# A change to a kernel

A Trainium2 kernel in raw Bass for eight cores. Each change is traced through the code before it is run; then its result is given, and at the end why.

## The inputs

From the reference program:

~~~python
kernel_name = 'mk_decoder_preln_d1_seqx_r2_6950f6'
~~~

The reference program's inputs, by name, type and shape, before any split over the cores:

~~~text
x: float32 [16, 100, 512]
ctx_1024: float32 [16, 722, 512]
L0_attn_qkv_w: float32 [1536, 512]
L0_attn_qkv_b: float32 [1536]
L0_attn_out_w: float32 [512, 512]
L0_attn_out_b: float32 [512]
L0_attn_decay_alpha: float32 [16]
L0_xattn_W_qkv: float32 [512, 1536]
L0_xattn_W_proj: float32 [512, 512]
L0_xattn_b_proj: float32 [512]
L0_ffn_router_w: float32 [16, 512]
L0_ffn_router_b: float32 [16]
L0_ffn_expert_w: float32 [16, 512, 512]
~~~

## The kernel

This version passes the check below. Parts that the changes do not touch are left out, as marked.

~~~python
from contextlib import ExitStack
import concourse.bass as bass
from concourse import mybir
F32 = mybir.dt.float32
F16 = mybir.dt.float16
ALU = mybir.AluOpType
ACT = mybir.ActivationFunctionType
AX = mybir.AxisListType
P = 128
NCORES = 8
B, T, D = 16, 100, 512
LB = B // NCORES
NTK = LB * T
S = 722
H, HD = 16, 32
E = 16
KD = D // P
HB = P // HD
NC = -(-S // P)
CS = [min(P, S - c * P) for c in range(NC)]
SH = S // 2
VW = 2 * HD + 1
NU = LB * KD
NSTEP = NU * NC
SROWS = 3 * HD
PADQ = P - T
WS = 64.0
# ... lines 28 to 33 left out
NRAW = 4
ESLOTS = 8
BANKS = 8
WARM_UP = 20
IDLE_PRODUCTS = 5
PIECES = [("qkv", 0, KD), ("qkv", 1, KD), ("qkv", 2, KD), ("ctx0", 0, KD // 2), ("ctx0", 1, KD // 2), ("xqkv", 1, KD),
          ("xqkv", 2, KD), ("wo", 0, KD), ("xqkv", 0, KD), ("ctx1", 0, KD // 2), ("expert", 0, KD), ("ctx1", 1, KD // 2),
          ("wp", 0, KD)]
PIECES += [("expert", e, KD) for e in range(1, E)]
CHUNKS = [(i, kd) for i, (_, _, n) in enumerate(PIECES) for kd in range(n)]
PIECE = {(name, k): i for i, (name, k, _) in enumerate(PIECES)}
def chunks_to(piece):
# ... lines 46 to 58 stand in the diff
    ("M4", 1, [("K", 5, 0)]),
    ((0, 0), 2, [("K", 5, 1), ("V", 1, 0), ("K", 6, 0), ("K", 6, 1), ("K", 7, 0), ("K", 7, 1)]),
    ((2, 0), 3, [("V", 1, 1), ("V", 1, 2), ("V", 1, 3), ("V", 1, 4), ("V", 1, 5)]), ((4, 3), KD, [("X", 0)]),
    (TURN_AT, 1, [("T", 0)]), (ROUTE_AT, 1, [("R", 0)]), ((6, 1), 2, [("E", 0), ("E", 1), ("E", 2)]),
    ((7, 1), 1, [("G", 0), ("I", 0)]), ((7, 3), 2, [("E", 3)]),
]
FILL_AT = {}
for _point, _units in (
        ("F1", [("K", 0, 0), ("K", 0, 1)]), ("F2", [("K", 1, 0)]), ("F3", [("K", 1, 1)]), ("F4", [("V", 0, 0)]),
        ("F5", [("V", 0, 1)]), ("F6", [("V", 0, 2)]), ("F7", [("V", 0, 3)]), ("F8", [("V", 0, 4), ("K", 2, 0)]),
        ("F9", [("K", 2, 1)]), ("F10", [("K", 3, 0), ("K", 3, 1), ("V", 0, 5)])):
    FILL_AT[_point] = [(unit, 0, 1) for unit in _units]
for _first, _parts, _units in DEALT:
    _i = POINTS.index(_first)
    for _k, _unit in enumerate(_units):
# ... lines 74 to 81 stand in the diff
    for _unit, _part, _parts in _units:
        if _part == _parts - 1:
            _at = (POINTS + ["tail1"])[POINTS.index(_point) + 1] if _point in POINTS else _point
            EVACUATE_AT.setdefault(_at, []).append(_unit)
FILL = [unit for units in FILL_AT.values() for unit, part, _ in units if part == 0]
FILL_NO = {unit: i for i, unit in enumerate(FILL)}
TURNED = [u for u in FILL if u[0] in "KVT"]
LATER = [u for u in FILL if u[0] != "E"]
SPLIT_AT, SPLIT_LO_AT = {}, {}
# ... lines 91 to 107 stand in the diff
        stack.enter_context(nc.sbuf_tensor("slab", [P, room], mybir.dt.uint8))
        cursor = [base]
        def at(name, shape, dt):
            n = mybir.dt.size(dt)
            for s in shape[1:]:
                n *= s
            t = nc.alloc_sbuf_tensor_at(name, shape, dt, offset=cursor[0])
            cursor[0] += -(-n // 32) * 32
            assert cursor[0] <= base + room, (name, cursor[0] - base - room)
            return t
        def pair(name, shape):
            return at(name + "_hi", shape, F16), at(name + "_lo", shape, F16)
        def ring(name, n, shape, dt):
            return [at(f"{name}{i}", shape, dt) for i in range(n)]
        def sem(name):
            return stack.enter_context(nc.semaphore(name))
        ident = at("ident", [P, P], F32)
        rows_place = cursor[0]
        rows = at("rows", [T, 3 * D + E], F32)
        vb_row, ob_row, pb_row = (rows[:, i * D:(i + 1) * D] for i in range(3))
        rb_row = rows[:, 3 * D:3 * D + E]
        decay_row = at("decay_row", [T, H], F32)
        qkb_col = at("qkb_col", [P, 2 * KD], F32)
        X = at("X", [T, LB, D], F32)
        xn = ring("xn", LB, [T, D], F32)
# ... lines 133 to 136 left out
        router_raw = at("router_raw", [P, KD, E], F32)
        rT_hi, rT_lo = pair("rT", [P, KD, E])
        eps_col = at("eps_col", [P, 1], F32)
        stats, mv = at("stats", [T, LB, 6], F32), at("mv", [T, LB, 2], F32)
        log_var, rstd, shift = (at(n, [T, LB], F32) for n in ("log_var", "rstd", "shift"))
        softplus = at("softplus", [T, 3, H], F32)
        sm_max, sm_sum = ring("sm_max", LB, [T, H], F32), ring("sm_sum", LB, [T, H], F32)
        negm = at("negm", [T, LB * H], F16)
        ident16 = at("ident16", [T, T], F16)
        att2 = ring("att2", 2, [T, HB, HD], F32)
        av_hi, av_lo = at("av_hi", [T, HB, HD], F32), at("av_lo", [T, HB, HD], F32)
        rden = at("rden", [T, HB], F32)
        lg, rep = (at(n, [T, LB, E + 2], F32) for n in ("lg", "rep"))
# ... lines 150 to 156 stand in the diff
        end, cursor[0] = cursor[0], rows_place
        ew_hi = at("ew0_hi", [P, KD, D], F16)
        assert cursor[0] <= rows_place + 2 * D * 4
        cursor[0] = end
        ew[0] = ew_hi, at("ew0_lo", [P, KD, D], F16)
        first = cursor[0]
        wqkv_hi, wqkv_lo = pair("wqkv", [P, 3, KD, D])
# ... lines 164 to 167 left out
        gateB = at("gateB", [P, E, NTK], F32)
# ... lines 169 to 171 left out
        plain = ring("plain", 2, [P, KD, T], F32)
# ... lines 173 to 175 left out
        for i, old in enumerate(("wx0", "ctx0", "wx1", "VA0", "wx2")):
# ... lines 177 to 179 left out
            if old == "VA0":
                plain += [at(f"plain{k}", [P, KD, T], F32) for k in (2, 3)]
# ... lines 182 to 184 left out
            elif old == "VA0":
                VA[0] = at("VA0", [P, NC, H, VW], F16)
# ... lines 187 to 201 left out
        QS = at("QS", [SROWS + 1, HB, KD, NTK], F16)
# ... lines 203 to 212 left out
        probs = ring("probs", LB, [T, KD, HB * T], F32)
        pT = ring("pT", LB, [T, KD, HB * T], F32)
        decay_bias = at("decay_bias", [T, KD, HB * T], F32)
        V1 = ring("V1", LB, [T, D], F32)
        neg_dist = at("neg_dist", [T, T], F32)
        cursor[0] = max(cursor[0], end)
        psum = stack.enter_context(nc.psum_tensor("psum", [P, BANKS, 512], F32))
        x_ld, ident_ld, rows_ld, qkb_ld, dist_ld, router_ld = (
            sem(f"{n}_ld") for n in ("x", "ident", "rows", "qkb", "dist", "router"))
        decay_ld = sem("decay_ld")
        first_ld = sem("first_ld")
        raw_ld = [sem(f"raw_ld{i}") for i in range(NRAW)]
        split_hi, split_lo, split_lo_pool, router_split = (
            sem(n) for n in ("split_hi", "split_lo", "split_lo_pool", "router_split"))
        zeros_set, eps_set, kbd_set, pad_set, ident_set = (
            sem(f"{n}_set") for n in ("zeros", "eps", "kbd", "pad", "ident"))
        sp_dve, sp_act, decay_set = sem("sp_dve"), sem("sp_act"), sem("decay_set")
        class Norm:
            def __init__(self, n):
                self.bn, self.var, self.log, self.rec, self.shift, self.xn, self.tr, self.hi, self.lo, self.bias = (
                    sem(f"ln{n}_{s}") for s in ("bn", "var", "log", "rec", "shift", "xn", "tr", "hi", "lo", "bias"))
        ln1, ln2, ln3 = Norm(1), Norm(2), Norm(3)
        ln1_xn1, k_ev, k_ev2 = sem("ln1_xn1"), sem("k_ev"), sem("k_ev2")
        qk_mm, qk_ev, v_mm, v_ev = sem("qk_mm"), sem("qk_ev"), sem("v_mm"), sem("v_ev")
        s1_mm, s1_t, s1_max, s1_exp, s1_rec, s1_nrm = (
            sem(f"s1_{n}") for n in ("mm", "t", "max", "exp", "rec", "nrm"))
        pT_tr, pT_ev, o1_mm, o1_hi, o1_lo = sem("pT_tr"), sem("pT_ev"), sem("o1_mm"), sem("o1_hi"), sem("o1_lo")
        out_mm, res1, q_mm, q_hi, q_lo = sem("out_mm"), sem("res1"), sem("q_mm"), sem("q_hi"), sem("q_lo")
        fill_mm, fill_hi, fill_free, plain_ev = sem("fill_mm"), sem("fill_hi"), sem("fill_free"), sem("plain_ev")
        ones_ld, qs_ld = sem("ones_ld"), [sem(f"qs_ld{i}") for i in range(2)]
        ks_ld = [sem(f"ks_ld{u}") for u in range(NU)]
        max_mm, max_rd, max_tr, max_ev = sem("max_mm"), sem("max_rd"), sem("max_tr"), sem("max_ev")
# ... lines 245 to 251 stand in the diff
        TOP_STEPS = 16
        def need(eng, s, v):
            if v > 0:
                eng.wait_ge(s, v)
        def filled(eng, unit):
            if unit[0] == "E":
                eng.wait_ge(plain_ev, unit[1] + 1)
            else:
                eng.wait_ge(fill_free, LATER.index(unit) + 1)
# ... lines 261 to 268 left out
        def expert_read(eng, e):
            if e < NH:
                eng.wait_ge(half_mm, e + 1)
            else:
                eng.wait_ge(e_mm, e - NH + 1)
        def add_no(e, b=None):
            return b * NH + e if e < NH else (LB - 1) * NH + e
# ... lines 276 to 299 left out
        def split_place_free(eng, piece):
            name, k, _ = PIECES[piece]
# ... lines 302 to 316 left out
            elif name == "expert":
                last = {2: [("K", KD - 1, 1), ("V", 0, NC - 1)], 3: [("K", NU - 1, 1)], 5: [("V", LB - 1, NC - 1)],
                        6: [("K", NU - 1, 1), ("V", LB - 1, NC - 1)]}[k]
                eng.wait_ge(fill_mm, max(FILL_NO[unit] for unit in last) + 1)
# ... lines 321 to 326 left out
        def bank(i, n=P, cols=512):
            return psum[0:n, i, 0:cols]
        def blocks(i, n=P, k=KD, width=P):
            return psum[0:n, i, 0:k * width].rearrange("p (k w) -> p k w", w=width)
        def tokens(b):
            return slice(b * T, b * T + T)
# ... lines 333 to 343 left out
        def _(sp):
            def load(piece):
# ... lines 346 to 353 left out
                sp.dma_start(raw_of(piece), src).then_inc(raw_ld[piece % NRAW], 16)
            sp.dma_start(X[:], x_in).then_inc(x_ld, 16)
            first, halves = raw_of(0), (slice(0, KD // 2), slice(KD // 2, KD))
            sp.dma_start(first[:, halves[0], :], qkv_w[0][:, halves[0], :]).then_inc(first_ld, 16)
            sp.dma_start(ident[:], ident_in).then_inc(ident_ld, 16)
            sp.dma_start(first[:, halves[1], :], qkv_w[0][:, halves[1], :]).then_inc(raw_ld[0], 16)
            sp.dma_start(decay_row[:], decay).then_inc(decay_ld, 16)
            sp.dma_start(neg_dist[:], dist_in).then_inc(dist_ld, 16)
            load(1)
            sp.dma_start(qkb_col[:], qk_bias).then_inc(qkb_ld, 16)
            load(2)
            sp.dma_start(rows[:], row_bias).then_inc(rows_ld, 16)
            sp.dma_start(router_raw[:], router_w).then_inc(router_ld, 16)
            for piece in range(3, PIECE["wp", 0] + 1):
                load(piece)
            def stack_queries(i):
                f = (slice(0, 1), slice(1, KD))[i]
                sp.wait_ge(q_lo, f.stop)
                for r, part in enumerate((qx_hi, qx_lo, qx_hi)):
                    sp.dma_start(QS[HD * r:HD * r + HD, :, f, :], part[:, f, :]).then_inc(qs_ld[i], 16)
            def stack_keys(u):
                filled(sp, ("K", u, 1))
                if u >= 4:
                    sp.wait_ge(st_mm, (u - 3) * NC)
                for r, part in enumerate((k_hi, k_hi, k_lo)):
                    sp.dma_start(KS[u // 2 % 2][HD * r:HD * r + HD, :, u % 2:u % 2 + 1, :],
                                 part[:, u % 4:u % 4 + 1, :]).then_inc(ks_ld[u], 16)
            sp.wait_ge(o1_mm, LB)
            for p in range(2):
                sp.dma_start(KS[p][SROWS:SROWS + 1, :, :, :], ones_in).then_inc(ones_ld, 16)
            stack_keys(0)
            stack_keys(1)
            stack_queries(0)
            stack_queries(1)
            stack_keys(2)
            stack_keys(3)
            nxt = [PIECE["expert", 1]]
            def load_next():
# ... lines 392 to 413 stand in the diff
                sp.wait_ge(e_add, add_no(E - 1) + 1 + half)
                ks = slice(half * KD // 2, (half + 1) * KD // 2)
                sp.dma_start(y_out[:, ks, :], acc[:, ks, :]).then_inc(y_st, 16)
            sp.wait_ge(y_st, 32)
        @block.gpsimd
        def _(pool):
# ... lines 420 to 424 left out
            for h in range(H):
                pool.tensor_scalar(decay_bias[:, h // HB, (h % HB) * T:(h % HB + 1) * T], neg_dist[:],
                                   softplus[:, 0, h:h + 1], None, ALU.mult).then_inc(decay_set, 1)
            def add_bias(st, b, bias):
                normalisation(pool, st, b)
                pool.tensor_tensor(X[:, b, :], X[:, b, :], bias, ALU.add).then_inc(st.bias, 1)
            def scale_probs(m):
# ... lines 432 to 435 left out
                pool.tensor_tensor(pr, pr, sm_sum[b][:, heads].unsqueeze(2).to_broadcast([T, H // 2, T]),
                                   ALU.mult).then_inc(s1_nrm, 1)
            def split(chunk):
# ... lines 439 to 445 left out
                pool.tensor_tensor(lo[:, kd, :], raw_of(piece)[:, kd, :], hi[:, kd, :],
                                   ALU.subtract).then_inc(split_lo_pool, 1)
# ... lines 448 to 457 left out
            for k in range(2):
                for chunk in chunks_of(PIECE["ctx1", k]):
# ... lines 460 to 471 left out
            for n in range(NSTEP):
# ... lines 473 to 475 left out
                pool.tensor_tensor(P_lo[r][0:m, 0:HB * T], P32[n % len(P32)][0:m, :], P_hi[r][0:m, 0:HB * T],
                                   ALU.subtract).then_inc(p_los, 1)
                if c == PV_LAG and u > 0:
                    add_parts(u - 1)
                for chunk in SPLIT_AT.get((u, c), []):
                    split(chunk)
                if (u, c) == (NU - 1, NC - 1):
                    add_parts(NU - 1)
            def add_expert(i, cols):
                need(pool, e_add, i)
# ... lines 486 to 492 stand in the diff
                t = plain[e % len(plain)][:]
                g = gateB[:, e, tokens(0)].unsqueeze(1).to_broadcast([P, KD, T])
                pool.tensor_tensor(t, t, g, ALU.mult).then_inc(plain_mul, 1)
                pool.wait_ge(plain_mul, e + 1)
                need(pool, e_add, e)
                pool.tensor_tensor(acc[:, :, tokens(0)], acc[:, :, tokens(0)], t, ALU.add).then_inc(e_add, 1)
            for e in range(NH):
                filled(pool, ("I", 1))
                pool.wait_ge(half_mul, e + 1)
                add_expert(add_no(e, 1), tokens(1))
            for e in FULL[:-1]:
                pool.wait_ge(e_mul, e - NH + 1)
                add_expert(add_no(e), slice(0, NTK))
        @block.scalar
        def _(act):
            def split(chunk):
# ... lines 509 to 511 left out
                elif kd == 0 or chunk == KD // 2:
                    act.wait_ge(raw_ld[piece % NRAW], 16 * (piece // NRAW + 1))
                if kd == 0:
                    split_place_free(act, piece)
                last = act.activation(split_of(piece)[0][:, kd, :], raw_of(piece)[:, kd, :], ACT.Copy,
                                      scale=weight_scale(piece))
                last.then_inc(split_hi, 1)
            def split_piece(name, k=0):
                for chunk in chunks_of(PIECE[name, k]):
                    split(chunk)
            def split_half(name, k, half):
                for chunk in chunks_of(PIECE[name, k])[half * KD // 2:(half + 1) * KD // 2]:
                    split(chunk)
            def inverse_std(st, b):
# ... lines 526 to 528 left out
                act.activation(rstd[:, b:b + 1], log_var[:, b:b + 1], ACT.Exp, scale=-0.5).then_inc(st.rec, 1)
            def normalised(st, b):
                act.wait_ge(st.shift, b + 1)
                act.activation(xn[b][:], X[:, b, :], ACT.Identity, bias=shift[:, b:b + 1],
                               scale=rstd[:, b:b + 1]).then_inc(st.xn, 1)
            def turned_hi(st, b, bk):
                act.wait_ge(st.tr, b + 1)
                act.activation(nT_hi[:, :, tokens(b)], blocks(bk, width=T), ACT.Copy).then_inc(st.hi, 1)
# ... lines 537 to 552 left out
            def qk_out(i):
                act.wait_ge(qk_mm, i + 1)
                src = psum[:, 4 + i % 4, 0:NTK]
                if i < KD:
                    act.activation(qT[:, i, :], src, ACT.Identity, bias=qkb_col[:, i:i + 1],
                                   scale=1.0 / WS).then_inc(qk_ev, 1)
                    return
                for j in range(HB // 2):
                    r = slice(HD * j, HD * j + HD)
                    last = act.activation(kbd[r, i - KD, :, j, :], src[r, :].rearrange("p (b t) -> p b t", b=LB),
                                          ACT.Identity, bias=qkb_col[r, i:i + 1], scale=1.0 / WS)
                last.then_inc(k_ev, 1)
# ... lines 565 to 577 left out
            def exponentials(m):
                b, hf = m // 2, m % 2
                act.wait_ge(s1_max, m + 1)
                for h in range(hf * H // 2, (hf + 1) * H // 2):
                    pr = probs[b][:, h // HB, (h % HB) * T:(h % HB + 1) * T]
                    last = act.activation(pr, pr, ACT.Exp, bias=sm_max[b][:, h:h + 1], accum_out=sm_sum[b][:, h:h + 1])
                last.then_inc(s1_exp, 1)
            def turned_probs(m):
                b, hf = m // 2, m % 2
                for f2 in range(2):
                    act.wait_ge(pT_tr, 2 * m + f2 + 1)
                    act.activation(pT[b][:, 2 * hf + f2, :], bank(turn_bank(m, f2), T, HB * T),
                                   ACT.Copy).then_inc(pT_ev, 1)
            def attended_hi(b):
                act.wait_ge(o1_mm, b + 1)
                act.activation(attT_hi[:, :, tokens(b)], blocks(ATTEND_BANK + b, width=T), ACT.Copy).then_inc(o1_hi, 1)
            def evacuate(point):
                for unit in EVACUATE_AT.get(point, []):
# ... lines 596 to 599 left out
                    if unit[0] == "E":
# ... lines 601 to 603 left out
                        act.activation(plain[e % len(plain)][:], blocks(bk, width=T), ACT.Copy).then_inc(plain_ev, 1)
                        continue
                    if unit[0] == "K":
                        _, u, hf = unit
                        if u >= 4:
                            act.wait_ge(ks_ld[u - 4], 16 * STACK_DMAS)
                        act.activation(k_hi[:, u % 4, SH * hf:SH * hf + SH], bank(bk, P, SH), ACT.Copy,
                                       scale=1.0 / WS).then_inc(fill_hi, 1)
                    elif unit[0] == "V":
                        _, b, c = unit
                        if c == 0:
                            act.wait_ge(pad_set, 1 if b == 0 else 2)
                        act.activation(VA[b][0:CS[c], c, :, 0:HD], blocks(bk, CS[c], H, HD), ACT.Copy,
                                       scale=1.0 / WS).then_inc(fill_hi, 1)
                    else:
                        act.activation(nT_hi[:, :, tokens(unit[1])], blocks(bk, width=T), ACT.Copy).then_inc(fill_hi, 1)
# ... lines 620 to 651 left out
            for f in range(KD):
                act.wait_ge(q_mm, f + 1)
                act.activation(qx_hi[:, f, :], bank(Q_BANKS[f], P, NTK), ACT.Copy, scale=1.0 / WS).then_inc(q_hi, 1)
# ... lines 655 to 658 left out
            act.activation(ident16[:], ident[0:T, 0:T], ACT.Copy).then_inc(ident_set, 1)
            def max_out(u):
                b, f = u // KD, u % KD
                act.wait_ge(max_tr, u + 1)
                act.activation(QS[SROWS:SROWS + 1, :, f, tokens(b)],
                               psum[SROWS:SROWS + 1, 2, 0:HB * T].rearrange("o (j t) -> o j t", j=HB),
                               ACT.Copy).then_inc(max_ev, 1)
            def attended_again_hi(u):
                b, f = u // KD, u % KD
                act.wait_ge(at_tr, u + 1)
                act.activation(attT_hi[:, f, tokens(b)], psum[:, 6 + u % 2, 300:300 + T], ACT.Copy).then_inc(at_hi, 1)
# ... lines 670 to 675 left out
            for n in range(NSTEP):
# ... lines 677 to 682 left out
                act.activation(P_hi[r][0:m, 0:HB * T], bank(4 + n % 2, m, HB * T), ACT.Exp, scale=SCALE)
                need(act, p_los, n - len(P32) + 1)
                act.activation(P32[n % len(P32)][0:m, :], bank(4 + n % 2, m, HB * T), ACT.Exp, scale=SCALE).then_inc(p_exp, 1)
# ... lines 686 to 688 left out
                for chunk in SPLIT_AT.get((u, c), []):
# ... lines 690 to 693 left out
                    normalised(ln3, 0)
                if (u, c) == after(ROUTE_AT, 2):
                    gate_exp(0)
            attended_again_hi(NU - 1)
            evacuate("tail1")
            inverse_std(ln3, 1)
            normalised(ln3, 1)
# ... lines 701 to 707 stand in the diff
            def split(chunk):
                piece, kd = CHUNKS[chunk]
                if chunk in ON_POOL:
                    return
                if first_of_engine(chunk):
                    split_place_free(dve, piece)
                dve.wait_ge(split_hi, chunk + 1)
                hi, lo = split_of(piece)
                dve.scalar_tensor_tensor(out=lo[:, kd, :], in0=raw_of(piece)[:, kd, :], scalar=weight_scale(piece),
                                         in1=hi[:, kd, :], op0=ALU.mult, op1=ALU.subtract).then_inc(split_lo, 1)
            def split_piece(name, k=0):
                for chunk in chunks_of(PIECE[name, k]):
                    split(chunk)
            def split_half(name, k, half):
                for chunk in chunks_of(PIECE[name, k])[half * KD // 2:(half + 1) * KD // 2]:
                    split(chunk)
            def statistics(st, b):
                dve.bn_stats(stats[:, b, :], X[:, b, :]).then_inc(st.bn, 1)
                dve.wait_ge(st.bn, b + 1)
                dve.bn_aggr(mv[:, b, :], stats[:, b, :]).then_inc(st.var, 1)
            def scale_shift(st, b):
                dve.wait_ge(st.rec, b + 1)
                dve.scalar_tensor_tensor(out=shift[:, b:b + 1], in0=mv[:, b, 0:1], scalar=-1.0, in1=rstd[:, b:b + 1],
                                         op0=ALU.mult, op1=ALU.mult).then_inc(st.shift, 1)
            def turned_lo(st, b, bk):
                dve.wait_ge(st.hi, b + 1)
                dve.scalar_tensor_tensor(out=nT_lo[:, :, tokens(b)], in0=blocks(bk, width=T), scalar=1.0,
                                         in1=nT_hi[:, :, tokens(b)], op0=ALU.mult, op1=ALU.subtract).then_inc(st.lo, 1)
# ... lines 736 to 741 left out
            dve.tensor_scalar(xn[1][:], X[:, 1, :], mv[:, 1, 0:1], rstd[:, 1:2], ALU.subtract, ALU.mult).then_inc(ln1_xn1, 1)
# ... lines 743 to 761 left out
            def keys_out(i):
                dve.wait_ge(qk_mm, i + 1)
                for j in range(HB // 2, HB):
                    r = slice(HD * j, HD * j + HD)
                    last = dve.tensor_scalar(kbd[r, i - KD, :, j, :],
                                             psum[r, 4 + i % 4, 0:NTK].rearrange("p (b t) -> p b t", b=LB), 1.0 / WS,
                                             qkb_col[r, i:i + 1], ALU.mult, ALU.add)
                last.then_inc(k_ev2, 1)
            def v_out(b):
                dve.wait_ge(v_mm, b + 1)
                dve.scalar_tensor_tensor(out=V1[b][:], in0=bank(b, T), scalar=1.0 / WS, in1=vb_row, op0=ALU.mult,
# ... lines 773 to 777 left out
            def logits(m):
# ... lines 779 to 781 left out
                dve.scalar_tensor_tensor(out=probs[b][:, f, :], in0=psum[0:T, bk:bk + 2, 0:HB * T], scalar=SCALE,
                                         in1=decay_bias[:, f, :], op0=ALU.mult, op1=ALU.add).then_inc(s1_t, 1)
                dve.wait_ge(s1_t, m + 1)
                dve.tensor_reduce(sm_max[b][:, half(hf)], by_head(b)[:, half(hf), :], AX.X, ALU.max,
# ... lines 786 to 789 left out
                dve.reciprocal(sm_sum[b][:, half(hf)], sm_sum[b][:, half(hf)]).then_inc(s1_rec, 1)
            def attended_lo(b):
                dve.wait_ge(o1_hi, b + 1)
                dve.scalar_tensor_tensor(out=attT_lo[:, :, tokens(b)], in0=blocks(ATTEND_BANK + b, width=T), scalar=1.0,
                                         in1=attT_hi[:, :, tokens(b)], op0=ALU.mult, op1=ALU.subtract).then_inc(o1_lo, 1)
            def residual(b, src, bias, done):
                dve.wait_ge(bias, b + 1)
# ... lines 797 to 805 stand in the diff
                t = tmp[i % 2][:, :, 0:n]
                if len(src.shape) == 4:
                    t = t.rearrange("p (k f) t -> p k f t", f=src.shape[2])
                    g = gateB[:, e, cols].unsqueeze(1).unsqueeze(1).to_broadcast([P, src.shape[1], src.shape[2], n])
                else:
                    g = gateB[:, e, cols].unsqueeze(1).to_broadcast([P, KD, n])
                return dve.tensor_tensor(t, src, g, ALU.mult)
            def evacuate(point):
                for unit in EVACUATE_AT.get(point, []):
                    i, bk, kind = FILL_NO[unit], fill_bank(unit), unit[0]
                    if kind == "E":
                        continue
                    if kind in "KVT":
# ... lines 819 to 821 left out
                    if kind == "K":
                        _, u, hf = unit
# ... lines 824 to 826 left out
                        last = dve.scalar_tensor_tensor(out=k_lo[:, u % 4, cols], in0=bank(bk, P, SH), scalar=1.0 / WS,
                                                        in1=k_hi[:, u % 4, cols], op0=ALU.mult, op1=ALU.subtract)
                    elif kind == "V":
                        _, b, c = unit
                        va = VA[b][0:CS[c], c, :, :]
                        last = dve.scalar_tensor_tensor(out=va[:, :, HD + 1:VW], in0=blocks(bk, CS[c], H, HD),
                                                        scalar=1.0 / WS, in1=va[:, :, 0:HD], op0=ALU.mult,
                                                        op1=ALU.subtract)
                    elif kind == "T":
                        cols = tokens(unit[1])
                        last = dve.scalar_tensor_tensor(out=nT_lo[:, :, cols], in0=blocks(bk, width=T), scalar=1.0,
                                                        in1=nT_hi[:, :, cols], op0=ALU.mult, op1=ALU.subtract)
                    elif kind == "X":
                        b = unit[1]
                        dve.wait_ge(ln2.bias, b + 1)
                        last = dve.scalar_tensor_tensor(out=X[:, b, :], in0=bank(bk, T), scalar=1.0 / WS,
                                                        in1=X[:, b, :], op0=ALU.mult, op1=ALU.add)
                    elif kind == "R":
                        b = unit[1]
# ... lines 846 to 852 stand in the diff
                    last.then_inc(fill_free, 1)
                    if kind == "X":
                        filled(dve, unit)
                        statistics(ln3, unit[1])
            keys_out(4)
            keys_out(5)
            keys_out(6)
# ... lines 860 to 866 left out
            split_piece("xqkv", 1)
# ... lines 868 to 872 left out
            split_piece("xqkv", 2)
# ... lines 874 to 879 left out
            split_piece("wo")
            evacuate("F5")
            dve.wait_ge(router_ld, 16)
            dve.tensor_scalar(rT_hi[:], router_raw[:], WS, None, ALU.mult).then_inc(router_split, 1)
            dve.wait_ge(router_split, 1)
            dve.scalar_tensor_tensor(out=rT_lo[:], in0=router_raw[:], scalar=WS, in1=rT_hi[:], op0=ALU.mult,
                                     op1=ALU.subtract).then_inc(router_split, 1)
# ... lines 887 to 904 left out
            for f in range(KD):
                dve.wait_ge(q_hi, f + 1)
                dve.scalar_tensor_tensor(out=qx_lo[:, f, :], in0=bank(Q_BANKS[f], P, NTK), scalar=1.0 / WS,
                                         in1=qx_hi[:, f, :], op0=ALU.mult, op1=ALU.subtract).then_inc(q_lo, 1)
# ... lines 909 to 916 left out
            def normalise(u):
# ... lines 918 to 922 left out
                scale = rden[:].unsqueeze(2).to_broadcast([T, HB, HD])
                dve.tensor_tensor(av_hi[:], pv[:, :, 0:HD], scale, ALU.mult).then_inc(nrm, 1)
                dve.tensor_tensor(av_lo[:], pv[:, :, HD + 1:VW], scale, ALU.mult).then_inc(nrm, 1)
            def attended_again_lo(u):
                b, f = u // KD, u % KD
                dve.wait_ge(at_hi, u + 1)
                dve.scalar_tensor_tensor(out=attT_lo[:, f, tokens(b)], in0=psum[:, 6 + u % 2, 300:300 + T], scalar=1.0,
                                         in1=attT_hi[:, f, tokens(b)], op0=ALU.mult, op1=ALU.subtract).then_inc(at_lo, 1)
# ... lines 931 to 961 left out
            def residual_with_router(b):
                dve.tensor_scalar(gsum[:, b, 5:6], gsum[:, b, 4:5], EPS, None, ALU.mult).then_inc(x2e_set, 1)
                dve.wait_ge(x2e_set, 2 * b + 1)
                dve.tensor_scalar(x2e[b][:], X[:, b, :], gsum[:, b, 5:6], None, ALU.add).then_inc(x2e_set, 1)
# ... lines 966 to 969 left out
            for n in range(NSTEP):
# ... lines 971 to 979 left out
                for chunk in SPLIT_LO_AT.get((u, c), []):
# ... lines 981 to 991 left out
            normalise(NU - 1)
            attended_again_lo(NU - 1)
            evacuate("tail2")
            scale_shift(ln3, 1)
            evacuate("tail4")
            evacuate("tail5")
# ... lines 998 to 1008 stand in the diff
                split_piece("expert", e)
            for e in FULL:
                if e + 6 < E:
                    split_piece("expert", e + 6)
                bk = EBANKS[(e - NH) % 4]
                if e < E - 1:
                    dve.wait_ge(e_mm, e - NH + 1)
                    src = psum[:, bk:bk + 2, 0:2 * NTK].rearrange("p k (f t) -> p k f t", f=2)
# ... lines 1017 to 1022 stand in the diff
                need(dve, e_add, i - 1)
                t = tmp[i % 2][:, ks, :]
                src = psum[:, EBANKS[(len(FULL) - 1) % 4] + half, 0:2 * NTK].rearrange("p (f t) -> p f t", f=2)
                dve.tensor_tensor(t, src, g, ALU.mult).then_inc(e_mul, 1)
                dve.wait_ge(e_mul, len(FULL) + half)
                dve.wait_ge(e_add, i)
                dve.tensor_tensor(acc[:, ks, :], acc[:, ks, :], t, ALU.add).then_inc(e_add, 1)
        @block.tensor
        def _(pe):
            def product(dst, stationary, moving, arrive=None, part=0, parts=1):
                n = 0
                for kd in range(KD):
                    if arrive is not None and n * parts // (3 * KD) == part:
                        arrive(kd)
                    for a, b in split3(*stationary(kd), *moving(kd)):
                        if n * parts // (3 * KD) == part:
                            mm = pe.matmul(dst, a, b, start=(n == 0), stop=(n == 3 * KD - 1), skip_group_check=parts > 1)
                        n += 1
                return mm
            def transposes(dst, src):
                for kd in range(KD):
                    last = pe.transpose(dst[:, kd, 0:T], src[0:T, kd * P:kd * P + P], ident[0:T, 0:T])
                return last
# ... lines 1046 to 1048 left out
            def arriving(name, k=0):
                return lambda kd: is_split(pe, PIECE[name, k], kd)
            def keep_warm(bk, operand, n):
                for _ in range(n):
                    pe.matmul(bank(bk, P, 2 * NTK), operand[:, 0, 0:P], operand[:, 0:2, 0:NTK], start=True, stop=True)
# ... lines 1054 to 1069 left out
            def scores(m):
                b, hf = m // 2, m % 2
                for f2 in range(2):
                    f = 2 * hf + f2
                    mm = pe.matmul(bank(score_bank(m, f2), T, HB * T), qT[:, f, tokens(b)],
                                   kbd[:, f, b, :, :].rearrange("p j t -> p (j t)"), start=True, stop=True)
                mm.then_inc(s1_mm, 1)
# ... lines 1077 to 1086 left out
            def attend(b):
                pe.wait_ge(pT_ev, 4 * b + 4)
                pe.wait_ge(v_ev, b + 1)
                for f in range(KD):
                    for j in range(HB):
                        h = f * HB + j
                        mm = pe.matmul(psum[HD * j:HD * j + HD, ATTEND_BANK + b, f * T:f * T + T],
                                       V1[b][:, h * HD:h * HD + HD], pT[b][:, f, j * T:j * T + T], start=True, stop=True)
                mm.then_inc(o1_mm, 1)
# ... lines 1096 to 1101 left out
            def expert(e, dst, cols, half_done=None, part=0, parts=1):
                hi, lo = ew[e % ESLOTS]
                mm = None
                for nb in range(KD):
# ... lines 1106 to 1108 left out
                    mm = product(dst(nb), lambda kd: (hi[:, kd, n], lo[:, kd, n]),
                                 lambda kd: (nT_hi[:, kd, cols], nT_lo[:, kd, cols]))
                    if half_done is not None and nb == KD // 2 - 1:
                        mm.then_inc(half_done, 1)
                return mm
            def fill(point):
                for unit, part, parts in FILL_AT.get(point, []):
                    i, bk, kind = FILL_NO[unit], fill_bank(unit), unit[0]
                    if i >= 2:
                        filled(pe, FILL[i - 2])
                    if kind == "K":
                        _, u, hf = unit
# ... lines 1121 to 1124 left out
                        mm = product(bank(bk, P, SH), lambda kd: (wx[1][0][:, kd, f], wx[1][1][:, kd, f]),
                                     lambda kd: (ctx_hi[b][:, kd, cols], ctx_lo[b][:, kd, cols]), None, part, parts)
                    elif kind == "V":
                        _, b, c = unit
# ... lines 1129 to 1131 left out
                        mm = product(bank(bk, CS[c]), lambda kd: (ctx_hi[b][:, kd, cols], ctx_lo[b][:, kd, cols]),
                                     lambda kd: (wx[2][0][:, kd, :], wx[2][1][:, kd, :]), None, part, parts)
                    elif kind == "X":
                        b = unit[1]
                        is_split(pe, PIECE["wp", 0])
                        mm = product(bank(bk, T), lambda kd: (attT_hi[:, kd, tokens(b)], attT_lo[:, kd, tokens(b)]),
                                     lambda kd: (wop_hi[:, kd, :], wop_lo[:, kd, :]),
                                     lambda kd: pe.wait_ge(at_lo, b * KD + kd + 1), part, parts)
                    elif kind == "T":
                        pe.wait_ge(ln3.xn, unit[1] + 1)
                        mm = transposes(blocks(bk, width=T), xn[unit[1]])
                    elif kind == "R":
# ... lines 1144 to 1146 left out
                        mm = product(bank(bk, T, E), lambda kd: (nT_hi[:, kd, tokens(b)], nT_lo[:, kd, tokens(b)]),
                                     lambda kd: (rT_hi[:, kd, :], rT_lo[:, kd, :]))
                    elif kind == "G":
                        b = unit[1]
                        pe.wait_ge(top_dve, (b + 1) * TOP_STEPS)
                        mm = pe.transpose(bank(bk, E, T), gate[:, b, :], ident[0:T, 0:T])
                    elif kind == "I":
                        pe.wait_ge(x2e_set, 2 * unit[1] + 2)
                        mm = transposes(blocks(bk, width=T), x2e[unit[1]])
                    else:
# ... lines 1157 to 1159 left out
                        mm = expert(e, lambda nb: psum[:, bk, nb * T:nb * T + T], tokens(0), None, part, parts)
                    if part == parts - 1:
                        mm.then_inc(fill_mm, 1)
# ... lines 1163 to 1202 left out
            def scores_for_max(h):
# ... lines 1204 to 1211 left out
                for i in range(2):
                    mm = pe.matmul(bank(max_bank(h) + i, T, SH), QS[0:SROWS, j, f, tokens(b)],
                                   KS[u // 2 % 2][0:SROWS, j, u % 2, SH * i:SH * i + SH], start=True, stop=True)
                mm.then_inc(max_mm, 1)
            def turn_max(u):
# ... lines 1217 to 1219 left out
                for j in range(HB):
                    mm = pe.matmul(psum[SROWS:SROWS + 1, 2, j * T:j * T + T], negm[:, u * HB + j:u * HB + j + 1],
                                   ident16[:], start=True, stop=True)
                mm.then_inc(max_tr, 1)
            def weighted_values(n):
# ... lines 1225 to 1234 left out
                for j in range(HB):
# ... lines 1236 to 1238 left out
                    mm = pe.matmul(psum[:, 6 + u % 2, o:o + HD + 1], P_lo[r][0:m, q], VA[b][0:m, c, h, 0:HD + 1],
                                   start=False, stop=(c == NC - 1), skip_group_check=True)
                mm.then_inc(pv_mm, 1)
# ... lines 1242 to 1245 left out
            def warm_until(unit, n):
                filled(pe, FILL[FILL_NO[unit] - 2])
                keep_warm(fill_bank(unit), wop_hi, n)
# ... lines 1249 to 1256 left out
            for n in range(NSTEP):
# ... lines 1258 to 1262 left out
                for j in range(HB):
                    mm = pe.matmul(psum[0:m, 4 + n % 2, j * T:j * T + T],
                                   KS[u // 2 % 2][:, j, u % 2, c * P:c * P + m], QS[:, j, f, tokens(b)],
                                   start=True, stop=True)
                mm.then_inc(st_mm, 1)
# ... lines 1268 to 1273 left out
                fill((u, c))
                if (u, c) in IDLE_AT:
                    warm_until(IDLE_AT[u, c], IDLE_PRODUCTS)
                if c == HB - 1 and u + 1 < NU:
                    turn_max(u + 1)
            for n in range(NSTEP - PV_LAG, NSTEP):
                weighted_values(n)
# ... lines 1281 to 1295 stand in the diff
                expert(e, lambda nb: psum[:, bk, nb * T:nb * T + T], tokens(1)).then_inc(half_mm, 1)
            for i, e in enumerate(FULL):
                bk = EBANKS[i % 4]
                if i >= 4:
                    pe.wait_ge(e_mul, i - 3)
# ... lines 1301 to 1306 stand in the diff
                expert(e, lambda nb: psum[:, bk + nb // 2, nb % 2 * NTK:nb % 2 * NTK + NTK], slice(0, NTK),
                       e_mm if e == E - 1 else None).then_inc(e_mm, 1)
def kernel(x, ctx_1024, L0_attn_qkv_w, L0_attn_qkv_b, L0_attn_out_w, L0_attn_out_b, L0_attn_decay_alpha,
           L0_xattn_W_qkv, L0_xattn_W_proj, L0_xattn_b_proj, L0_ffn_router_w, L0_ffn_router_b, L0_ffn_expert_w):
    import numpy as np
    import concourse.bacc as bacc
    from concourse.bass_utils import run_bass_kernel_spmd
# ... lines 1314 to 1324 left out
    tokens = np.arange(T, dtype=np.float32)
    shared = {
# ... lines 1327 to 1331 left out
        "expert_w": whole(np.asarray(L0_ffn_expert_w).reshape(E, KD, P, D).transpose(0, 2, 1, 3)),
# ... lines 1333 to 1351 left out
~~~

## The check

Each version is built for the chip and then run in the instruction-level simulator with its race detector on. The run must end, and the outputs must be finite and agree with the reference within bounds. A version can fail by a data race, a semaphore race, a deadlock, NaN or inf, wrong values, a read of memory that it has not written, or a refusal by the build. The simulator fills memory that was never written with NaN and refuses most reads of bytes that still belong to an earlier tile.

## Change 1, to the kernel above

~~~diff
--- before.py
+++ after.py
@@ -46,13 +46,13 @@
     return sum(n for _, _, n in PIECES[:piece + 1])
 def chunks_of(piece):
     return range(chunks_to(piece) - PIECES[piece][2], chunks_to(piece))
-NH = 7
+NH = 8
 STEPS = [(u, c) for u in range(NU) for c in range(NC)]
 STD_AT, NORM_AT, TURN_AT, ROUTE_AT = (5, 2), (5, 3), (5, 4), (6, 0)
 def after(step, n):
     return STEPS[STEPS.index(step) + n]
 IDLE_AT = {(5, 1): ("T", 0), (5, 2): ("T", 0), (5, 3): ("T", 0), (5, 5): ("R", 0)}
-IDLE_TAIL = {"tail4": (("T", 1), 10), "tail6": (("G", 1), 8)}
+GATE_SCALE = 4096.0
 POINTS = [f"M{j}" for j in range(HB + 1)] + STEPS
 DEALT = [
     ("M0", 2, [("K", 4, 0), ("K", 4, 1)]),
@@ -74,8 +74,8 @@
         for _part in range(_parts):
             FILL_AT.setdefault(POINTS[_i + _k * _parts + _part], []).append((_unit, _part, _parts))
 for _point, _units in (
-        ("tail1", [("E", 4)]), ("tail2", [("X", 1)]), ("tail3", [("E", 5)]), ("tail4", [("T", 1), ("E", 6)]),
-        ("tail5", [("R", 1)]), ("tail6", [("G", 1), ("I", 1)])):
+        ("tail1", [("E", 4)]), ("tail2", [("X", 1)]), ("tail3", [("E", 5), ("E", 6)]), ("tail4", [("T", 1), ("E", 7)]),
+        ("tail5", [("R", 1)]), ("tail6", [("I", 1)])):
     FILL_AT[_point] = [(unit, 0, 1) for unit in _units]
 EVACUATE_AT = {}
 for _point, _units in FILL_AT.items():
@@ -91,17 +91,18 @@
 ON_POOL = {i for i, (piece, _) in enumerate(CHUNKS) if PIECES[piece][0].startswith("ctx")}
 for _unit, _piece in ((e, PIECE["expert", e]) for e in range(1, NH)):
     _hi = {4: (2, 3, 4, 5), 5: (1, 4, 5, 5)}.get(_unit, (1, 2, 3, 5))
-    _lo = {4: ((4, 4), (4, 5), (5, 4), (5, 4)), 5: ((5, 4), (6, 4), (6, 5), (6, 5)),
-           6: ((7, 1), (7, 2), (7, 4), (7, 5))}.get(_unit, ((_unit, 2), (_unit, 4), (_unit, 4), (_unit + 1, 1)))
+    _lo = {4: ((4, 4), (4, 4), (4, 5), (5, 2)), 5: ((5, 4), (5, 5), (6, 1), (6, 2)), 6: ((6, 4), (6, 5), (6, 5), (7, 1)),
+           7: ((7, 2), (7, 4), (7, 4), (7, 5))}.get(_unit, ((_unit, 2), (_unit, 4), (_unit, 4), (_unit + 1, 1)))
     for _c, _point, _chunk in zip(_hi, _lo, chunks_of(_piece)):
         SPLIT_AT.setdefault((_unit, _c), []).append(_chunk)
         SPLIT_LO_AT.setdefault(_point, []).append(_chunk)
-HALF_BANKS = (2, 3, 4, 5, 6, 7, 2)
+HALF_BANKS = (2, 3, 4, 7, 6, 5, 2, 3)
 FULL = list(range(NH, E))
-EBANKS = (0, 4, 6, 2)
+EBANKS = (0, 6, 4, 2)
+GATE_GROUPS = ((7, 0, range(0, 5)), (6, 0, range(5, 10)), (5, 0, range(10, 15)), (FILL_NO["R", 1] % 2, 0, range(15, E)))
 def decoder_layer(nc, x_in, ctx_in, qkv_w, out_w, xqkv_w, xproj_w, router_w, expert_w, qk_bias, row_bias, decay,
                   ident_in, dist_in, ones_in, y_out):
-    gate_dram = nc.dram_tensor("gate_scratch", [LB, E, T], F32, kind="Internal").ap()
+    gate_dram = nc.dram_tensor("gate_scratch", [E, T], F32, kind="Internal").ap()
     with ExitStack() as stack:
         base = -(-nc.sbuf_base // 64) * 64
         room = nc.sbuf_usable_end - base - 128
@@ -150,7 +151,8 @@
         top8 = at("top8", [T, LB, 8], F32)
         mask, ex, gate = (at(n, [T, LB, E], F32) for n in ("mask", "ex", "gate"))
         gsum = at("gsum", [T, LB, 8], F32)
-        gateT = ring("gateT", LB, [E, T], F32)
+        gateT = at("gateT", [E, T], F32)
+        gate_hi, gate_lo = (at(n, [T, E], F16) for n in ("gate_hi", "gate_lo"))
         raw = ring("raw", NRAW, [P, KD * D], F32)
         wop_hi, wop_lo = pair("wop", [P, KD, D])
         ew = [None] * ESLOTS
@@ -245,7 +247,8 @@
         st_mm, p_exp, p_los, pv_mm = sem("st_mm"), sem("p_exp"), sem("p_los"), sem("pv_mm")
         nrm, att_rd, at_tr, at_hi, at_lo = sem("nrm"), sem("att_rd"), sem("at_tr"), sem("at_hi"), sem("at_lo")
         lg_set, top_dve, lg_exp, x2e_set = (sem(n) for n in ("lg_set", "top_dve", "lg_exp", "x2e_set"))
-        gate_out, gate_ld = sem("gate_out"), [[sem(f"gate_ld{b}_{part}") for part in range(2)] for b in range(LB)]
+        gate_out, gate_ld = sem("gate_out"), [sem(f"gate_ld{part}") for part in range(2)]
+        gate_split, gate_mm, gate_ev = sem("gate_split"), sem("gate_mm"), sem("gate_ev")
         half_mm, half_mul, plain_mul = sem("half_mm"), sem("half_mul"), sem("plain_mul")
         e_mm, e_mul, e_add, y_st = sem("e_mm"), sem("e_mul"), sem("e_add"), sem("y_st")
         STACK_DMAS = 3
@@ -392,22 +395,18 @@
                 if nxt[0] < len(PIECES):
                     load(nxt[0])
                     nxt[0] += 1
-            def send_gates(b):
-                filled(sp, ("G", b))
-                sp.dma_start(gate_dram[b], gateT[b][:]).then_inc(gate_out, 16)
-                sp.wait_ge(gate_out, 16 * (b + 1))
+            def send_gates():
+                filled(sp, ("G", 0))
+                sp.dma_start(gate_dram[:], gateT[:]).then_inc(gate_out, 16)
+                sp.wait_ge(gate_out, 16)
                 for part in range(2):
                     es = slice(part * NH, NH if part == 0 else E)
-                    sp.dma_start(gateB[:, es, tokens(b)],
-                                 gate_dram[b][es, :].partition_broadcast(P)).then_inc(gate_ld[b][part], 16)
+                    sp.dma_start(gateB[:, es, tokens(0)], gate_dram[es, :].partition_broadcast(P)).then_inc(gate_ld[part], 16)
             for u in range(NU - 1):
                 load_next()
                 if u + 4 < NU:
                     stack_keys(u + 4)
-            send_gates(0)
-            while nxt[0] <= PIECE["expert", NH - 1 + NRAW]:
-                load_next()
-            send_gates(1)
+            send_gates()
             while nxt[0] < len(PIECES):
                 load_next()
             for half in range(2):
@@ -486,7 +485,7 @@
                 a = acc[:, :, cols]
                 t = tmp[i % 2][:, :, 0:cols.stop - cols.start]
                 pool.tensor_tensor(a, a, t, ALU.add).then_inc(e_add, 1)
-            pool.wait_ge(gate_ld[0][0], 16)
+            pool.wait_ge(gate_ld[0], 16)
             filled(pool, ("I", 0))
             for e in range(NH):
                 filled(pool, ("E", e))
@@ -701,7 +700,15 @@
             evacuate("tail3")
             evacuate("tail4")
             gate_exp(1)
-            for e in range(NH, E):
+            def gates_out():
+                for k, (bk, o, es) in enumerate(GATE_GROUPS):
+                    act.wait_ge(gate_mm, k + 1)
+                    act.activation(gateB[:, es.start:es.stop, tokens(1)],
+                                   psum[:, bk, o:o + len(es) * T].rearrange("p (e t) -> p e t", t=T), ACT.Copy,
+                                   scale=1.0 / GATE_SCALE).then_inc(gate_ev, 1)
+            split_piece("expert", NH)
+            gates_out()
+            for e in range(NH + 1, E):
                 split_piece("expert", e)
         @block.vector
         def _(dve):
@@ -797,9 +804,14 @@
                 dve.scalar_tensor_tensor(out=X[:, b, :], in0=src, scalar=1.0 / WS, in1=X[:, b, :], op0=ALU.mult,
                                          op1=ALU.add).then_inc(done, 1)
                 dve.wait_ge(done, b + 1)
+            def gates_spread(b, e):
+                if b == 0:
+                    dve.wait_ge(gate_ld[0 if e < NH else 1], 16)
+                else:
+                    dve.wait_ge(gate_ev, next(k for k, (_, _, es) in enumerate(GATE_GROUPS) if e in es) + 1)
             def multiply(i, e, src, cols):
                 for b in range(cols.start // T, cols.stop // T):
-                    dve.wait_ge(gate_ld[b][0 if e < NH else 1], 16)
+                    gates_spread(b, e)
                 keys_stacked(dve)
                 need(dve, e_add, i - 1)
                 n = cols.stop - cols.start
@@ -846,7 +858,7 @@
                         last = dve.scalar_tensor_tensor(out=lg[:, b, 0:E], in0=bank(bk, T, E), scalar=1.0 / WS,
                                                         in1=rb_row, op0=ALU.mult, op1=ALU.add)
                     elif kind == "G":
-                        last = dve.tensor_copy(gateT[unit[1]][:], bank(bk, E, T))
+                        last = dve.tensor_copy(gateT[:], bank(bk, E, T))
                     else:
                         keys_stacked(dve)
                         last = dve.tensor_copy(acc[:, :, tokens(unit[1])], blocks(bk, width=T))
@@ -998,11 +1010,16 @@
             largest_logits(1)
             router_softmax(1)
             gates(1)
+            dve.tensor_scalar(gate_hi[:], gate[:, 1, :], GATE_SCALE, None, ALU.mult).then_inc(gate_split, 1)
+            dve.wait_ge(gate_split, 1)
+            dve.scalar_tensor_tensor(out=gate_lo[:], in0=gate[:, 1, :], scalar=GATE_SCALE, in1=gate_hi[:], op0=ALU.mult,
+                                     op1=ALU.subtract).then_inc(gate_split, 1)
             residual_with_router(1)
+            split_piece("expert", NH)
             evacuate("tail6")
-            for e in range(NH, NH + 3):
-                split_piece("expert", e)
             for e in range(NH):
+                if e in (3, 5):
+                    split_piece("expert", NH + e // 2)
                 dve.wait_ge(half_mm, e + 1)
                 multiply(add_no(e, 1), e, blocks(HALF_BANKS[e], width=T), tokens(1)).then_inc(half_mul, 1)
             for e in range(NH + 3, NH + 6):
@@ -1017,6 +1034,8 @@
                     multiply(add_no(e), e, src, slice(0, NTK)).then_inc(e_mul, 1)
             for half in range(2):
                 dve.wait_ge(e_mm, len(FULL) + half)
+                for b in range(LB):
+                    gates_spread(b, E - 1)
                 g = gateB[:, E - 1, :].unsqueeze(1).to_broadcast([P, 2, NTK])
                 ks = slice(2 * half, 2 * half + 2)
                 i = add_no(E - 1)
@@ -1281,15 +1300,25 @@
             fill("tail1")
             turn_attended(NU - 1)
             for i in range(2, 6):
-                if f"tail{i}" in IDLE_TAIL:
-                    warm_until(*IDLE_TAIL[f"tail{i}"])
                 fill(f"tail{i}")
+            def spread_gates():
+                pe.wait_ge(gate_split, 2)
+                filled(pe, ("R", 1))
+                for bk, o, es in GATE_GROUPS:
+                    for j, e in enumerate(es):
+                        for i, part in enumerate((gate_hi, gate_lo)):
+                            mm = pe.matmul(psum[:, bk, o + j * T:o + j * T + T], part[:, e:e + 1].to_broadcast([T, P]),
+                                           ident16[:], start=(i == 0), stop=(i == 1))
+                    mm.then_inc(gate_mm, 1)
             pe.wait_ge(at_lo, NU)
             for e in range(NH):
-                if e == 2:
-                    warm_until(*IDLE_TAIL["tail6"])
+                bk = HALF_BANKS[e]
+                if e == 3:
+                    spread_gates()
                     fill("tail6")
-                bk = HALF_BANKS[e]
+                for k, (gate_bank, _, _) in enumerate(GATE_GROUPS):
+                    if e >= 3 and gate_bank == bk:
+                        pe.wait_ge(gate_ev, k + 1)
                 if bk in HALF_BANKS[:e]:
                     pe.wait_ge(half_mul, HALF_BANKS.index(bk) + 1)
                 is_split(pe, PIECE["expert", e])
@@ -1301,6 +1330,7 @@
                 elif bk == 0:
                     pe.wait_ge(fill_free, len(LATER))
                     pe.wait_ge(plain_ev, NH)
+                    pe.wait_ge(gate_ev, len(GATE_GROUPS))
                 else:
                     pe.wait_ge(half_mul, max(k + 1 for k, bank in enumerate(HALF_BANKS) if bank in (bk, bk + 1)))
                 is_split(pe, PIECE["expert", e])
~~~

### Trace

1. The hunks, in order.
   - Constants: `NH` 7→8; `IDLE_TAIL` removed; `GATE_SCALE` added. Tail fills become E4 | X1 | E5,E6 | T1,E7 | R1 | I1, so ("G", 1) is gone.
   - Split points change for experts 4 to 7. `HALF_BANKS`, `EBANKS` and `GATE_GROUPS` (banks 7, 6, 5 and the parity bank of R1) change.
   - `gate_dram` and `gateT` become single; `gate_hi` and `gate_lo` are new. Semaphores: `gate_ld[part]`, `gate_split`, `gate_mm`, `gate_ev`.
   - SP sends gates for batch 0 only. Pool waits on `gate_ld[0]`. ACT gains `gates_out`. DVE gains `gates_spread` and the gate split, and reorders its splits. PE gains `spread_gates` and new bank waits.

2. Numbering with NH = 8. `add_no(e,0)` gives 0..7, `add_no(e,1)` gives 8..15, and a full expert gives 8+e, so 16..23. Pool does eight batch-0 adds, eight batch-1 adds, then the full ones but the last, in that order. Does the first `multiply` (i=8) need an add that comes after it? It needs `e_add` ≥ 7, met by batch-0 adds that do not use `tmp`. For i=15 it needs 14, which is adds 0..13. The two-slot ring holds.

3. Split order. DVE's points for expert 4 are (4,4),(4,4),(4,5),(5,2); for 5, (5,4),(5,5),(6,1),(6,2); for 6, (6,4),(6,5),(6,5),(7,1); for 7, (7,2),(7,4),(7,4),(7,5). They rise with the chunk number, so the counter thresholds keep their meaning. The high parts of 5 are at (5,1),(5,4),(5,5),(5,5), and those of 7 at (7,1),(7,2),(7,3),(7,5). Each is no later than its low part. The tight one is chunk 3 of expert 7, both parts at (7,5). ACT's step there waits on PE and Pool. No printed wait needs DVE's later work of that step.

4. Is expert 7's raw data there at (7,1)? SP's `for u in range(NU - 1)` calls `load_next()` seven times from expert 1, so expert 7 is requested before `send_gates()`. Reuse of its raw place concerns expert 3, split by (4,1). What `split_place_free` waits for when k=7 is in lines left out. The same helper already handled that piece, and no printed line shows a late occupant.

5. The fill pair E4=a, X1=a+1, E5=a+2, E6=a+3, T1=a+4, E7=a+5, R1=a+6, I1=a+7. By `filled(pe, FILL[i - 2])`, E5 waits for E4, E6 for X1, T1 for E5, E7 for E6, R1 for T1, I1 for E7. ACT empties E units in tail1, tail3 and tail4; DVE skips E and empties X1, T1, R1, I1 in rising order. Normalisation of batch 1 precedes ACT's tail3, so T1's `ln3.xn` wait cannot depend on E7. E7's `plain[1]` belonged to E1, consumed by Pool after `gate_ld[0]`, which depends only on G0 through SP. No cycle.

6. The gate split: `dve.tensor_scalar(gate_hi[:], gate[:, 1, :], GATE_SCALE, ...)` follows `gates(1)` with no printed wait. Is it a same-engine read after write? The Trainium skill states that the flush after a Vector op does not make that safe, so a wait is needed. The body of `gates` is left out. `residual_with_router` reads `gsum[:, b, 4:5]` directly after it, also without a printed wait, so a wait inside is plausible but not shown. The low part waits for `gate_split` ≥ 1, and PE for 2. A gate of at most 1 times 4096 fits fp16, and high plus low keeps about 22 bits.

7. `spread_gates`. The stationary operand is `part[:, e:e+1].to_broadcast([T, P])`, 100×128 in fp16 with step 0; the moving one is `ident16`, 100×100. Output (p,t) is gate[t,e] on all 128 partitions. Five regions of 100 fill 500 of 512 columns. Does a later `start` in the bank spoil an earlier region? As the Trainium skill describes PSUM, it clears bits and not data, and each two-product group is closed before the next begins. Both operands sit in SBUF; `ident16` was used by `turn_max` on this queue.

8. Banks under that writing.
   - Banks 6 and 7 held weighted values and turned outputs, bank 5 the last scores. `pe.wait_ge(at_lo, NU)` follows the reads of the turned outputs, whose production followed the last exponentials and normalisation.
   - Halves 0, 1, 2 use 2, 3, 4, so none meets a gate bank.
   - The fourth group uses R1's parity bank after `filled(pe, ("R", 1))`; I1 goes to the other parity, after E7's evacuation. `fill_bank` is left out, but the i−2 rule fits a parity of two banks.
   - Halves 3, 4, 5 use 7, 6, 5 and wait for `gate_ev` 1, 2, 3. Halves 6, 7 return to 2, 3 and wait for `half_mul` 1, 2.

9. Full banks: i=0 takes 0 and 1 after all fills, `plain_ev` 8 and `gate_ev` 4. i=1 takes 6, 7 and waits for max(5,4)=5. i=2 takes 4, 5: max(3,6)=6. i=3 takes 2, 3: 8. i=4 waits for `e_mul` 1. Every earlier reader is covered.

10. Is there a cycle in the tail? DVE splits expert 8 before emptying I1; it needs ACT's high part, SP's load, and place 0 free at `half_mm` 1. PE reaches that without batch 1's gates. PE at e=3 needs `gate_split` 2, already issued by DVE, and `x2e_set` 4, issued before that split. ACT's `gates_out` then follows. DVE's half 0 waits for `gate_ev` 1; its split of 9 at e=3 needs ACT after `gates_out` and `half_mm` 2. PE first needs `half_mul` at e=6. Pool's batch 1 needs I1, which DVE emptied before the loop. All move forward.

11. `gateB`: DMAs write tokens(0), ACT writes tokens(1), disjoint addresses. Parts are 0..7 and 8..15 with a semaphore each; Pool reads 0..7 after `gate_ld[0]`. For the full experts `multiply` waits for both batches, and the last halves call `gates_spread(b, E - 1)`, giving `gate_ld[1]` and `gate_ev` 4. Earlier tenants of that place precede `gate_mm` through PE's order. SBUF growth is 64 bytes for the new tiles against a removed 416-byte slot, so space shrinks.

12. Weighing: every printed new wait closes. The riskiest new access is DVE's read of `gate[:, 1, :]`; its closing line is unseen inside `gates`, supported by the adjacent `gsum` read. The PSUM reuse closes through `gate_ev`. The forecast is a pass, with a data race on `gate` or a stall over place 7 as the remaining doubts.

Verdict before the run: it passes the check (chance of passing: 80 in 100).

### Result

The version passed the check. It also gave the right result on a Trainium2 chip.

## Why change 1 passed

A near version failed with a data race:

~~~text
PsumBankConflict: PSUM bank conflict (core 0): DVE READ(psum) and the earlier Activation READ(psum) both use PSUM bank 3, partitions 0-31, and nothing orders them: the earlier instruction is Activation instruction #314 and engine DVE is only synchronized with Activation instructions through #311.
Prior Instruction I-1186 : ACT Activation wait:S[gate_mm]>=4 out=[dt.float32@gateB_105_set+3100:[[3200, 128], [1, 100]]] in=[dt.float32@psum_set+1936:[[4096, 128], [1, 100]], 0, 0.000244140625, 0] func=ActivationFunctionType.Copy  update:S[gate_ev]++1
[cut]
~~~

From that version to this one:

~~~diff
--- before.py
+++ after.py
@@ -100,5 +100,5 @@
 FULL = list(range(NH, E))
 EBANKS = (0, 6, 4, 2)
-GATE_GROUPS = ((7, 0, range(0, 5)), (6, 0, range(5, 10)), (5, 0, range(10, 15)), (3, KD * T, range(15, E)))
+GATE_GROUPS = ((7, 0, range(0, 5)), (6, 0, range(5, 10)), (5, 0, range(10, 15)), (FILL_NO["R", 1] % 2, 0, range(15, E)))
 def decoder_layer(nc, x_in, ctx_in, qkv_w, out_w, xqkv_w, xproj_w, router_w, expert_w, qk_bias, row_bias, decay,
                   ident_in, dist_in, ones_in, y_out):
@@ -1304,4 +1304,5 @@
             def spread_gates():
                 pe.wait_ge(gate_split, 2)
+                filled(pe, ("R", 1))
                 for bk, o, es in GATE_GROUPS:
                     for j, e in enumerate(es):
@@ -1330,4 +1331,5 @@
                     pe.wait_ge(fill_free, len(LATER))
                     pe.wait_ge(plain_ev, NH)
+                    pe.wait_ge(gate_ev, len(GATE_GROUPS))
                 else:
                     pe.wait_ge(half_mul, max(k + 1 for k, bank in enumerate(HALF_BANKS) if bank in (bk, bk + 1)))
~~~

The easiest place to break is the fourth gate group, expert 15 alone: ACT reads its PSUM bank while DVE reads half-expert products. The deciding rule is a skill page's, enforced by the checker: two engines may not touch one bank × quadrant at once, reads included and whatever the columns.

The near version put the group at `(3, KD * T, range(15, E))`, columns 400 to 499 of bank 3. Half 1 has columns 0 to 399 there, since `HALF_BANKS[1]` is 3. The message names ACT's read waiting for `gate_mm` ≥ 4 (#314), with DVE synchronised only through #311. The DVE read is likely half 1's `multiply`: `gates_spread(1, 1)` waits for `gate_ev` ≥ 1, the first of four reads, and half 7 would already have waited for 2.

`FILL_NO["R", 1] % 2` moves the group to a bank no half uses. Two lines guard the new place. `filled(pe, ("R", 1))` lets DVE finish reading the router logits before PE overwrites them. `pe.wait_ge(gate_ev, len(GATE_GROUPS))` holds the first full expert, in banks 0 and 1, until ACT has read the group. The I1 fill takes the other parity, so DVE's read of it stays clear. A version with the new bank but without those two waits is not run.

The trace in hindsight. The forecast was right. Step 8 decided it: halves 0, 1 and 2 use banks 2, 3 and 4, so none meets a gate bank, and the fourth group follows `filled(pe, ("R", 1))`. Step 9 adds `gate_ev` 4 before banks 0 and 1 are reused. No step about the banks proved false. Step 6 has one slip: in the changed code the gate split stands between `gates(1)` and `residual_with_router(1)`, so the `gsum` read comes directly after `gates(1)` only in the kernel before the change. Step 6 rested on the left-out body of `gates`, step 4 on the left-out part of `split_place_free`, and step 8 on the left-out `fill_bank`. The pass settles the doubts about `gate` and place 7 for the checker; the chip gave the right result in its own run.

To carry over. When a small PSUM result is packed into the free columns of a bank in use, check every other engine's reads of that whole bank: disjoint columns, even between two reads, do not remove the conflict.
